# A change to a kernel

A Trainium2 kernel in Tile for eight cores. Each change is traced through the code before it is run; then its result is given, and at the end why.

## The inputs

From the reference program:

~~~python
kernel_name = 'mk_xattn_seq_d2_seqx_r4_6cfafa'
~~~

The reference program's inputs, by name, type and shape, before any split over the cores:

~~~text
x: bfloat16 [16, 256, 512]
ctx_2048: bfloat16 [16, 256, 512]
mask_1x1xSxS2_fc1: bfloat16 [1, 1, 256, 256]
mask_Bx1xSxS2_ff1: bfloat16 [16, 1, 256, 256]
L0_xattn_ln1_s: bfloat16 [512]
L0_xattn_ln1_b: bfloat16 [512]
L0_xattn_w_qkv: bfloat16 [512, 1536]
L0_xattn_b_qkv: bfloat16 [1536]
L0_xattn_w_ao: bfloat16 [512, 512]
L0_xattn_b_ao: bfloat16 [512]
L0_xattn_ln2_s: bfloat16 [512]
L0_xattn_ln2_b: bfloat16 [512]
L0_xattn_w_q: bfloat16 [512, 512]
L0_xattn_b_q: bfloat16 [512]
L0_xattn_w_kv: bfloat16 [512, 1024]
L0_xattn_b_kv: bfloat16 [1024]
L0_xattn_w_co: bfloat16 [512, 512]
L0_xattn_b_co: bfloat16 [512]
L0_xattn_ln3_s: bfloat16 [512]
L0_xattn_ln3_b: bfloat16 [512]
L0_xattn_w1: bfloat16 [512, 2048]
L0_xattn_b1: bfloat16 [2048]
L0_xattn_w2: bfloat16 [2048, 512]
L0_xattn_b2: bfloat16 [512]
L1_xattn_theta_w: bfloat16 [128, 256]
L1_xattn_theta_b: bfloat16 [128]
L1_xattn_phi_w: bfloat16 [128, 256]
L1_xattn_phi_b: bfloat16 [128]
L1_xattn_g_w: bfloat16 [128, 256]
L1_xattn_g_b: bfloat16 [128]
L1_xattn_w_w: bfloat16 [256, 128]
L1_xattn_w_b: bfloat16 [256]
L1_xattn_bn_gamma: bfloat16 [256]
L1_xattn_bn_beta: bfloat16 [256]
L1_xattn_bn_mean: bfloat16 [256]
L1_xattn_bn_var: bfloat16 [256]
~~~

## The kernel

This version passes the check below.

~~~python
import concourse.bass as bass
import concourse.tile as tile
from concourse import mybir
from concourse.masks import make_identity
F32 = mybir.dt.float32
BF = mybir.dt.bfloat16
AF = mybir.ActivationFunctionType
OP = mybir.AluOpType
CORES = ("core_a", "core_b", "hbm")
EPS = 1e-5
SHIFT = 20.0
SCALE = 1.0 / (32.0 ** 0.5)
ROWS = [
    ("L0_xattn_ln1_s", 4), ("L0_xattn_ln1_b", 4), ("L0_xattn_b_qkv", 12),
    ("L0_xattn_ln2_s", 4), ("L0_xattn_ln2_b", 4), ("L0_xattn_b_q", 4), ("L0_xattn_b_kv", 8),
    ("L0_xattn_ln3_s", 4), ("L0_xattn_ln3_b", 4), ("L0_xattn_b1", 16),
    ("L1_xattn_theta_b", 1), ("L1_xattn_w_b", 2), ("L1_xattn_bn_gamma", 2),
    ("L1_xattn_bn_beta", 2), ("L1_xattn_bn_mean", 2), ("L1_xattn_bn_var", 2),
]
def input_shard_spec():
    return {
        "x": (CORES, None, None),
        "ctx_2048": (CORES, None, None),
        "mask_Bx1xSxS2_ff1": (CORES, None, None, None),
    }
def kernel(tc, ins, outs):
    nc = tc.nc
    out = outs[0]
    g = {k.replace("L0_xattn_", "").replace("L1_xattn_", "l1_"): v for k, v in ins.items()}
    with tc.sbuf_pool(name="const", bufs=1) as C, tc.sbuf_pool(name="big", bufs=1) as BIG, tc.sbuf_pool(name="work", bufs=2) as W, \
            tc.psum_pool(name="ps_sc", bufs=2) as PSC, tc.psum_pool(name="ps_cx", bufs=1) as PCX, tc.psum_pool(name="ps_dn", bufs=1) as PDN, \
            tc.psum_pool(name="ps_pj", bufs=2) as PPJ:
        def pj(dt=F32, w=512):
            return PPJ.tile([128, w], dt, name="pj", tag="pj")
        nc.scalar.preload_act_table_set("natural_log_exp_and_others")
        x_sb = C.tile([128, 4, 512], BF, name="x_sb")
        xv = ins["x"].rearrange("b (t p) h -> p b t h", p=128)
        for b in range(2):
            nc.sync.dma_start(out=x_sb[:, 2 * b:2 * b + 2, :], in_=xv[:, b])
        rofs = {}
        rows = []
        for gi_, names in enumerate((ROWS[:3], ROWS[3:])):
            rt = C.tile([128, 128], BF, name=f"rows{gi_}")
            nc.gpsimd.memset(rt[:], 0.0)
            r = 0
            for nm, n in names:
                rofs[nm.replace("L0_xattn_", "").replace("L1_xattn_", "l1_")] = (gi_, r)
                if gi_ == 0:
                    nc.scalar.dma_start(out=rt[r:r + n, :], in_=ins[nm].rearrange("(j p) -> j p", p=128))
                r += n
            rows.append(rt)
        def kview(nm):
            return g[nm].rearrange("(k p) n -> p k n", p=128)
        w_qkv = BIG.tile([128, 4, 1536], BF, name="w_qkv", tag="b0")
        for c in range(3):
            nc.sync.dma_start(out=w_qkv[:, :, c * 512:(c + 1) * 512], in_=kview("w_qkv")[:, :, c * 512:(c + 1) * 512])
        m1_nat = C.tile([128, 2, 256], BF, name="m1_nat")
        nc.sync.dma_start(out=m1_nat[:], in_=ins["mask_1x1xSxS2_fc1"].rearrange("a b (t p) k -> p (a b t) k", p=128))
        for nm, n in ROWS[3:]:
            gi_, r = rofs[nm.replace("L0_xattn_", "").replace("L1_xattn_", "l1_")]
            nc.sync.dma_start(out=rows[1][r:r + n, :], in_=ins[nm].rearrange("(j p) -> j p", p=128))
        c_sb = C.tile([128, 4, 512], BF, name="c_sb")
        nc.sync.dma_start(out=c_sb[:], in_=ins["ctx_2048"].rearrange("b (t p) h -> p (b t) h", p=128))
        wA = BIG.tile([128, 4, 2048], BF, name="wA", tag="b1")
        w_kv, w_ao, w_q = wA[:, :, 0:1024], wA[:, :, 1024:1536], wA[:, :, 1536:2048]
        nc.sync.dma_start(out=w_kv, in_=kview("w_kv"))
        nc.sync.dma_start(out=w_ao, in_=kview("w_ao"))
        bc = {}
        for nm, n in (("b_ao", 512), ("b_co", 512), ("b2", 512)):
            t = C.tile([128, n], BF, name="bc_" + nm)
            nc.sync.dma_start(out=t[:], in_=g[nm].rearrange("(a n) -> a n", a=1).broadcast_to([128, n]))
            bc[nm] = t
        mB_nat = C.tile([128, 4, 256], BF, name="mB_nat")
        nc.sync.dma_start(out=mB_nat[:], in_=ins["mask_Bx1xSxS2_ff1"].rearrange("a b (t p) k -> p (a b t) k", p=128))
        nc.sync.dma_start(out=w_q, in_=kview("w_q"))
        w_co = C.tile([128, 4, 512], BF, name="w_co")
        nc.sync.dma_start(out=w_co[:], in_=kview("w_co"))
        bpg = C.tile([128, 256], BF, name="bpg")
        nc.sync.dma_start(out=bpg[:, 0:128], in_=g["l1_phi_b"].rearrange("(a n) -> a n", a=1).broadcast_to([128, 128]))
        nc.sync.dma_start(out=bpg[:, 128:256], in_=g["l1_g_b"].rearrange("(a n) -> a n", a=1).broadcast_to([128, 128]))
        pgw = C.tile([128, 2, 256], BF, name="pgw")
        nc.sync.dma_start(out=pgw[:, 0, :], in_=g["l1_phi_w"][:, :])
        nc.sync.dma_start(out=pgw[:, 1, :], in_=g["l1_g_w"][:, :])
        th_w = C.tile([128, 256], BF, name="th_w")
        nc.sync.dma_start(out=th_w[:], in_=g["l1_theta_w"][:, :])
        ww = C.tile([128, 2, 128], BF, name="ww")
        nc.sync.dma_start(out=ww[:], in_=g["l1_w_w"].rearrange("(t p) c -> p t c", p=128))
        w1 = C.tile([128, 4, 2048], BF, name="w1")
        for c in range(2):
            nc.sync.dma_start(out=w1[:, :, c * 1024:(c + 1) * 1024], in_=kview("w1")[:, :, c * 1024:(c + 1) * 1024])
        w2 = C.tile([128, 16, 512], BF, name="w2")
        for c in range(2):
            nc.sync.dma_start(out=w2[:, c * 8:(c + 1) * 8, :], in_=kview("w2")[:, c * 8:(c + 1) * 8, :])
        ident = C.tile([128, 128], BF, name="ident")
        make_identity(nc, ident[:])
        ones128 = C.tile([128, 128], BF, name="ones128")
        nc.vector.memset(ones128[:], 1.0)
        epsc = C.tile([128, 1], F32, name="epsc")
        nc.vector.memset(epsc[:], EPS)
        vts = [C.tile([128, 128], F32, name=f"vt{i}") for i in range(2)]
        def load_vt(i):
            ps = pj(BF, 1024)
            nc.tensor.transpose(ps[:, 0:128], rows[i][:], ident[:])
            nc.vector.tensor_copy(vts[i][:], ps[:, 0:128])
        def vcol(nm, j=0, n=1):
            gi, o = rofs[nm]
            return vts[gi][:, o + j:o + j + n]
        def ln_stats(src, tiles):
            n = len(tiles)
            st = W.tile([128, n, 6], F32, name="ln_st", tag="st")
            mv = W.tile([128, n, 2], F32, name="ln_mv", tag="mv")
            rs = W.tile([128, n, 1], F32, name="ln_rs", tag="rs")
            for i, t in enumerate(tiles):
                nc.vector.bn_stats(st[:, i, :], src[:, t, :])
                nc.vector.bn_aggr(mv[:, i, :], st[:, i, :])
            nc.scalar.activation(rs[:], mv[:, :, 1:2], AF.Ln, bias=epsc[:, 0:1])
            nc.scalar.activation(rs[:], rs[:], AF.Exp, scale=-0.5)
            return mv, rs
        def ln_apply(src, tiles, mvrs):
            mv, rs = mvrs
            xn = W.tile([128, len(tiles), 512], BF, name="ln_xn", tag="xn")
            for i, t in enumerate(tiles):
                nc.vector.tensor_scalar(xn[:, i, :], src[:, t, :], mv[:, i, 0:1], rs[:, i, :],
                                        op0=OP.subtract, op1=OP.mult)
            return xn
        def ln_T(xn, dst, tok0, s_nm, b_nm):
            ps = pj(BF, 1024)
            for j in range(4):
                for i in range(2):
                    o = j * 256 + i * 128
                    nc.tensor.transpose(ps[:, o:o + 128], xn[:, i, j * 128:(j + 1) * 128], ident[:])
            for j in range(4):
                nc.vector.tensor_scalar(dst[:, j, tok0:tok0 + 256], ps[:, j * 256:(j + 1) * 256],
                                        vcol(s_nm, j), vcol(b_nm, j), op0=OP.mult, op1=OP.add)
        xT = W.tile([128, 4, 512], BF, name="xT", tag="xT")
        sts = [ln_stats(x_sb, [2 * b, 2 * b + 1]) for b in range(2)]
        xns = [ln_apply(x_sb, [2 * b, 2 * b + 1], sts[b]) for b in range(2)]
        load_vt(0)
        for b in range(2):
            ln_T(xns[b], xT, b * 256, "ln1_s", "ln1_b")
        mT_self = C.tile([128, 2, 256], BF, name="mT_self")
        mT_x = C.tile([128, 2, 2, 256], BF, name="mT_x")
        def mask_T(nat, t0, dst):
            ps = pj(BF, 1024)
            for kt in range(2):
                for qt in range(2):
                    nc.tensor.transpose(ps[:, kt * 256 + qt * 128:kt * 256 + qt * 128 + 128],
                                        nat[:, t0 + qt, kt * 128:(kt + 1) * 128], ident[:])
            nc.vector.tensor_copy(dst, ps[:, 0:512].rearrange("p (k q) -> p k q", k=2))
        qT = C.tile([128, 4, 512], BF, name="qT")
        kT = C.tile([128, 4, 512], BF, name="kT")
        v = C.tile([128, 4, 512], BF, name="v")
        q2T = C.tile([128, 4, 512], BF, name="q2T")
        k2T = C.tile([128, 4, 512], BF, name="k2T")
        v2 = C.tile([128, 4, 512], BF, name="v2")
        def projT(dst, m, w, c0, src, t0, n, bias, eng):
            ps = pj()
            for k in range(4):
                nc.tensor.matmul(ps[:, 0:n], lhsT=w[:, k, c0:c0 + 128], rhs=src[:, k, t0:t0 + n],
                                 start=(k == 0), stop=(k == 3))
            if eng == "act":
                nc.scalar.activation(dst[:, m, t0:t0 + n], ps[:, 0:n], AF.Identity, bias=bias)
            else:
                nc.vector.tensor_scalar(dst[:, m, t0:t0 + n], ps[:, 0:n], bias, None, op0=OP.add)
        def projN(dst, tt, w, c0, src, eng):
            ps = pj()
            for k in range(4):
                nc.tensor.matmul(ps[:], lhsT=src[:, k, tt * 128:(tt + 1) * 128], rhs=w[:, k, c0:c0 + 512],
                                 start=(k == 0), stop=(k == 3))
            if eng == "act":
                nc.scalar.activation(dst[:, tt, :], ps[:], AF.Copy)
            else:
                nc.vector.tensor_copy(dst[:, tt, :], ps[:])
        chk = C.tile([128, 8], F32, name="chk")
        shift = C.tile([128, 1], F32, name="shift")
        nc.vector.memset(shift[:], -SHIFT)
        onehot = C.tile([128, 4, 32], BF, name="onehot")
        nc.vector.memset(onehot[:], 0.0)
        nc.vector.memset(onehot[:, 0, :], 1.0)
        nc.vector.memset(onehot[:, 0, 1:4], 0.0)
        for j in range(1, 4):
            nc.vector.memset(onehot[:, j, j:j + 1], 1.0)
        sel = C.tile([128, 4, 128], BF, name="sel")
        for j in range(4):
            nc.vector.tensor_copy(sel[:, j, :].rearrange("p (h d) -> p h d", h=4),
                                  ident[:].rearrange("p (h d) -> p h d", h=4)[:, :, j:j + 1].broadcast_to([128, 4, 32]))
        cnt = {"u": 0, "g": 0}
        pend = []
        def flush():
            todo, pend[:] = list(pend), []
            for f in todo:
                f()
        def attn(b, q, k, vv, mT, ctxT):
            num = W.tile([128, 4, 256], F32, name="num", tag="num")
            den = PDN.tile([128, 512], F32, name="den", tag="den")
            def pv(hg, P):
                cx = PCX.tile([128, 512], F32, name="cx", tag="cx")
                for kt in range(2):
                    for h in range(4):
                        nc.tensor.matmul(cx[32 * h:32 * h + 32, 0:256],
                                         lhsT=vv[:, b * 2 + kt, hg * 128 + h * 32:hg * 128 + h * 32 + 32],
                                         rhs=P[:, h, kt, :], start=(kt == 0), stop=(kt == 1),
                                         tile_position=(0, 32 * h))
                for kt in range(2):
                    for h in range(4):
                        nc.tensor.matmul(den[32 * h:32 * h + 32, 0:256], lhsT=onehot[:, hg, :],
                                         rhs=P[:, h, kt, :], start=(hg == 0 and kt == 0),
                                         stop=(hg == 3 and kt == 1), tile_position=(0, 32 * h))
                nc.scalar.activation(num[:, hg, :], cx[:, 0:256], AF.Copy)
                if hg == 3:
                    pend.append(fin1)
            def fin1():
                gi = cnt["g"]
                cnt["g"] += 1
                rc = W.tile([128, 256], F32, name="rc", tag="rc")
                nc.vector.reciprocal(rc[:], den[:, 0:256])
                rcb = W.tile([128, 256], BF, name="rcb", tag="rcb")
                nc.scalar.activation(rcb[:], rc[:], AF.Copy, accum_out=chk[:, 2 * gi:2 * gi + 1])
                junk = W.tile([128, 256], BF, name="junk", tag="junk")
                nc.scalar.activation(junk[:], den[:, 0:256], AF.Copy, accum_out=chk[:, 2 * gi + 1:2 * gi + 2])
                pend.append(lambda: fin2(rcb))
            def fin2(rcb):
                for h2 in range(2):
                    ps = pj()
                    for j in range(2):
                        nc.tensor.matmul(ps[:, j * 256:(j + 1) * 256], lhsT=sel[:, 2 * h2 + j, :], rhs=rcb[:],
                                         start=True, stop=True)
                    nc.vector.tensor_tensor(ctxT[:, 2 * h2:2 * h2 + 2, b * 256:(b + 1) * 256],
                                            ps[:].rearrange("p (j q) -> p j q", j=2), num[:, 2 * h2:2 * h2 + 2, :],
                                            op=OP.mult)
            for hg in range(4):
                P = W.tile([128, 4, 2, 256], BF, name="P", tag="P", bufs=3)
                for pr in range(2):
                    sc = PSC.tile([128, 2, 512], F32, name="sc", tag="sc")
                    for kt in range(2):
                        for i in range(2):
                            h0 = 32 * (2 * pr + i)
                            nc.tensor.matmul(sc[:, i, kt * 256:(kt + 1) * 256],
                                             lhsT=k[h0:h0 + 32, hg, b * 256 + kt * 128:b * 256 + kt * 128 + 128],
                                             rhs=q[h0:h0 + 32, hg, b * 256:b * 256 + 256],
                                             start=True, stop=True)
                    u = cnt["u"]
                    cnt["u"] += 1
                    Pv = P[:, 2 * pr:2 * pr + 2, :, :].rearrange("p h k q -> p h (k q)")
                    nc.scalar.activation(Pv, sc[:], AF.Exp, scale=SCALE, bias=shift[:, 0:1])
                    yield
                    mb = mT.rearrange("p (o k) q -> p o (k q)", o=1).broadcast_to([128, 2, 512])
                    nc.vector.tensor_tensor(Pv, Pv, mb, op=OP.mult)
                    flush()
                pend.append(lambda hg=hg, P=P: pv(hg, P))
        def weave(main, slots):
            slots = list(slots)
            for i, _ in enumerate(main):
                for f in (slots[i] if i < len(slots) else []):
                    f[1]()
            for sl in slots[i + 1:]:
                for f in sl:
                    f[1]()
        def fold_bias(w, bname, voff, out_bc):
            br = W.tile([128, 4, 128], BF, name="br", tag="br")
            for k in range(4):
                nc.gpsimd.tensor_scalar(br[:, k, :], ones128[:], vcol(voff[0], voff[1] + k), None, op0=OP.mult)
            ps = pj()
            for k in range(4):
                nc.tensor.matmul(ps[:], lhsT=br[:, k, :], rhs=w[:, k, :], start=(k == 0), stop=(k == 3))
            nc.vector.tensor_tensor(out_bc[:], ps[:], bc[bname][:], op=OP.add)
        ctxT = C.tile([128, 4, 512], BF, name="ctxT")
        ctx2T = C.tile([128, 4, 512], BF, name="ctx2T")
        bao = C.tile([128, 512], BF, name="bao")
        bco = C.tile([128, 512], BF, name="bco")
        x1 = C.tile([128, 4, 512], BF, name="x1")
        x1T = W.tile([128, 4, 512], BF, name="x1T", tag="xT")
        x2T = W.tile([128, 4, 512], BF, name="x2T", tag="xT")
        cT = C.tile([128, 4, 512], BF, name="cT")
        def out_proj_tt(src, w, res, dst, tt):
            ps = pj()
            for k in range(4):
                nc.tensor.matmul(ps[:], lhsT=src[:, k, tt * 128:(tt + 1) * 128], rhs=w[:, k, :],
                                 start=(k == 0), stop=(k == 3))
            nc.vector.tensor_tensor(dst[:, tt, :], ps[:], res[:, tt, :], op=OP.add)
        def add_bias(dst, src, bcast, b):
            nc.gpsimd.tensor_tensor(dst[:, 2 * b:2 * b + 2, :], src[:, 2 * b:2 * b + 2, :],
                                    bcast[:].rearrange("p (o n) -> p o n", o=1).broadcast_to([128, 2, 512]), op=OP.add)
        def post_chain(b, src, w, res, dst, xT_, s_nm, b_nm, bcast):
            st = {}
            tl = [2 * b, 2 * b + 1]
            def norm():
                st["x"] = ln_apply(dst, tl, st["s"])
                add_bias(dst, dst, bcast, b)
            return [
                (520, lambda: out_proj_tt(src, w, res, dst, tl[0])),
                (520, lambda: out_proj_tt(src, w, res, dst, tl[1])),
                (0, lambda: st.__setitem__("s", ln_stats(dst, tl))),
                (0, norm),
                (900, lambda: ln_T(st["x"], xT_, b * 256, s_nm, b_nm)),
            ]
        def proj_list(ms, *args):
            return [(130 * 4 * args[5] // 256, lambda m=m: projT(args[0], m, args[1], args[2] + m * 128, args[3], args[4], args[5],
                                                       vcol(args[6], args[7] + m), args[8])) for m in ms]
        def cT_part(j0):
            ps = pj(BF, 1024)
            for jj in range(2):
                for t in range(4):
                    nc.tensor.transpose(ps[:, jj * 512 + t * 128:jj * 512 + t * 128 + 128],
                                        c_sb[:, t, (j0 + jj) * 128:(j0 + jj + 1) * 128], ident[:])
            nc.vector.tensor_copy(cT[:, j0:j0 + 2, :], ps[:].rearrange("p (j t) -> p j t", j=2))
        hT = C.tile([128, 16, 512], BF, name="hT")
        def mlp1(b):
            t0 = b * 256
            for f in range(16):
                ps = pj()
                for k in range(4):
                    nc.tensor.matmul(ps[:, 0:256], lhsT=w1[:, k, f * 128:(f + 1) * 128], rhs=x2T[:, k, t0:t0 + 256],
                                     start=(k == 0), stop=(k == 3))
                nc.scalar.activation(hT[:, f, t0:t0 + 256], ps[:, 0:256], AF.Gelu_apprx_tanh, bias=vcol("b1", f))
                yield
        def mlp2(b, n0=0, n=512):
            for tt in (2 * b, 2 * b + 1):
                ps = pj()
                for f in range(16):
                    nc.tensor.matmul(ps[:, 0:n], lhsT=hT[:, f, tt * 128:(tt + 1) * 128], rhs=w2[:, f, n0:n0 + n],
                                     start=(f == 0), stop=(f == 15))
                nc.vector.tensor_tensor(x1[:, tt, n0:n0 + n], ps[:, 0:n], x1[:, tt, n0:n0 + n], op=OP.add)
        pgT = C.tile([128, 2, 256], BF, name="pgT")
        wwT = C.tile([128, 256], BF, name="wwT")
        bns = C.tile([128, 2], F32, name="bns")
        cst = C.tile([128, 2], F32, name="cst")
        thb = C.tile([128, 1], BF, name="thb")
        AT = C.tile([128, 2, 2, 256], BF, name="AT")
        ob = C.tile([128, 2, 2], F32, name="ob")
        def l1_weights():
            ps = pj(BF, 1024)
            for ct in range(2):
                for w in range(2):
                    nc.tensor.transpose(ps[:, ct * 256 + w * 128:ct * 256 + w * 128 + 128],
                                        pgw[:, w, ct * 128:(ct + 1) * 128], ident[:])
            nc.vector.tensor_copy(pgT[:], ps[:, 0:512].rearrange("p (c o) -> p c o", c=2))
            nc.scalar.activation(bns[:], vcol("l1_bn_var", 0, 2), AF.Ln, bias=epsc[:, 0:1])
            nc.scalar.activation(bns[:], bns[:], AF.Exp, scale=-0.5)
            nc.vector.tensor_tensor(bns[:], bns[:], vcol("l1_bn_gamma", 0, 2), op=OP.mult)
            nc.vector.tensor_tensor(cst[:], vcol("l1_w_b", 0, 2), vcol("l1_bn_mean", 0, 2), op=OP.subtract)
            nc.vector.tensor_tensor(cst[:], cst[:], bns[:], op=OP.mult)
            nc.vector.tensor_tensor(cst[:], cst[:], vcol("l1_bn_beta", 0, 2), op=OP.add)
            nc.vector.tensor_copy(thb[:], vcol("l1_theta_b"))
            wws = C.tile([128, 2, 128], BF, name="wws")
            for t in range(2):
                nc.vector.tensor_scalar(wws[:, t, :], ww[:, t, :], bns[:, t:t + 1], None, op0=OP.mult)
            ps = pj(BF, 1024)
            for t in range(2):
                nc.tensor.transpose(ps[:, t * 128:(t + 1) * 128], wws[:, t, :], ident[:])
            nc.vector.tensor_copy(wwT[:], ps[:, 0:256])
        def l1_ctx(b):
            st = {}
            def pgm(m2):
                if m2 == 0:
                    st["pg"] = W.tile([128, 4, 256], BF, name="pg", tag="pg")
                pg = st["pg"]
                ps = pj()
                for mm in range(2):
                    m = m2 * 2 + mm
                    for ct in range(2):
                        nc.tensor.matmul(ps[:, mm * 256:(mm + 1) * 256],
                                         lhsT=c_sb[:, 2 * b + ct, m * 128:(m + 1) * 128], rhs=pgT[:, ct, :],
                                         start=(ct == 0), stop=(ct == 1))
                nc.vector.tensor_tensor(pg[:, m2 * 2:m2 * 2 + 2, :], ps[:].rearrange("p (m o) -> p m o", m=2),
                                        bpg[:].rearrange("p (a o) -> p a o", a=1).broadcast_to([128, 2, 256]), op=OP.add)
            def mt():
                pg = st["pg"]
                ps = pj()
                for m in range(4):
                    nc.tensor.matmul(ps[:, 0:128], lhsT=pg[:, m, 128:256], rhs=pg[:, m, 0:128],
                                     start=(m == 0), stop=(m == 3))
                st["MT"] = W.tile([128, 128], BF, name="MT", tag="MT")
                nc.vector.tensor_scalar(st["MT"][:], ps[:, 0:128], 1.0 / 512.0, None, op0=OP.mult)
            def uu():
                ps = pj()
                nc.tensor.matmul(ps[:, 0:256], lhsT=st["MT"][:], rhs=wwT[:], start=True, stop=True)
                st["U"] = W.tile([128, 256], BF, name="U", tag="U")
                nc.vector.tensor_copy(st["U"][:], ps[:, 0:256])
            def at():
                U = st["U"]
                ps = pj()
                for t in range(2):
                    nc.tensor.matmul(ps[:, t * 256:(t + 1) * 256], lhsT=th_w[:, t * 128:(t + 1) * 128], rhs=U[:],
                                     start=True, stop=True)
                nc.vector.tensor_copy(AT[:, b, :, :], ps[:].rearrange("p (t o) -> p t o", t=2))
                ps = pj()
                for t in range(2):
                    nc.tensor.matmul(ps[:, t:t + 1], lhsT=U[:, t * 128:(t + 1) * 128], rhs=thb[:], start=True, stop=True)
                nc.vector.tensor_tensor(ob[:, b, :], ps[:, 0:2], cst[:], op=OP.add)
            return [(520, lambda: pgm(0)), (520, lambda: pgm(1)), (250, mt), (130, uu), (350, at)]
        ev = [None]
        def final(b, n0, n):
            if n0 == 0:
                ev[0] = BIG.tile([128, 512 // n, 8, 2, n], BF, name=f"every{b}", tag=f"b{b}")
            every = ev[0][:, n0 // n]
            y = W.tile([128, 2, n], BF, name="y", tag="y")
            for t in range(2):
                ps = pj()
                for ct in range(2):
                    nc.tensor.matmul(ps[:, 0:n], lhsT=AT[:, b, ct, t * 128:(t + 1) * 128], rhs=x1[:, 2 * b + ct, n0:n0 + n],
                                     start=(ct == 0), stop=(ct == 1))
                nc.vector.scalar_tensor_tensor(y[:, t, :], ps[:, 0:n], ob[:, b, t:t + 1], x1[:, 2 * b + t, n0:n0 + n],
                                               op0=OP.add, op1=OP.add)
            with tc.collective(replica_groups=[list(range(8))], shared_outs=[every], sems=1) as cc:
                (recv,) = cc.sems
                cc.remote_dma_broadcast_einops(every.rearrange("p r t n -> p r (t n)"),
                                               y[:].rearrange("p t n -> p (t n)"),
                                               remote_sem=recv, repeat="R p f -> S p R f")
                cc.wait_inc(recv, 16, acquire=[every])
            ov = out.rearrange("(r b) (t p) n -> b r t p n", b=2, p=128)[b]
            for rr in range(8):
                nc.sync.dma_start(out=ov[rr].rearrange("t p n -> p t n")[:, :, n0:n0 + n], in_=every[:, rr, :, :])
        def pT(dst, m, c0, bias, eng):
            return (1040, lambda: projT(dst, m, w_qkv, c0 + m * 128, xT, 0, 512, bias, eng))
        def pN(dst, tt, w, c0, src, eng):
            return (1040, lambda: projN(dst, tt, w, c0, src, eng))
        ET = mybir.EngineType
        with tc.manual_schedule(engines={ET.PE, ET.Activation, ET.DVE, ET.Pool}):
            qk = []
            for m in range(4):
                qk.append(pT(qT, m, 0, vcol("b_qkv", m), "act"))
                qk.append(pT(kT, m, 512, vcol("b_qkv", 4 + m), "dve"))
            vs = [pN(v, tt, w_qkv, 1024, xT, "act" if tt % 2 else "dve") for tt in range(4)]
            for f in qk[:2]:
                f[1]()
            mask_T(m1_nat, 0, mT_self[:])
            load_vt(1)
            x1T = W.tile([128, 4, 512], BF, name="x1T", tag="xT")
            kv = [(900, lambda: cT_part(0)), (900, lambda: cT_part(2))]
            kv += [(1040, lambda m=m: projT(k2T, m, w_kv, m * 128, cT, 0, 512, vcol("b_kv", m), "act")) for m in range(4)]
            kv += [pN(v2, tt, w_kv, 512, cT, "act" if tt % 2 else "dve") for tt in range(4)]
            def xres(b):
                add_bias(x_sb, x_sb, bao, b)
            Q, K = qk[0::2], qk[1::2]
            weave(attn(0, qT, kT, v, mT_self[:], ctxT),
                  [[Q[1], vs[0]], [K[1], vs[1]], [Q[2]], [K[2]], [Q[3]], [K[3]], [vs[2]], [vs[3]]])
            chA = post_chain(0, ctxT, w_ao, x_sb, x1, x1T, "ln2_s", "ln2_b", bco)
            q2A = [(520, lambda m=m: projT(q2T, m, w_q, m * 128, x1T, 0, 256, vcol("b_q", m), "act")) for m in range(4)]
            fao = (1040, lambda: fold_bias(w_ao, "b_ao", ("b_qkv", 8), bao))
            fco = (1040, lambda: fold_bias(w_co, "b_co", ("b_kv", 4), bco))
            weave(attn(1, qT, kT, v, mT_self[:], ctxT),
                  [[fao, (0, lambda: xres(0)), (0, lambda: xres(1)), kv[0]], [kv[1]], [fco], [chA[0], chA[1], chA[2]],
                   [chA[3], kv[2], kv[3]], [chA[4]], q2A[:2], q2A[2:]])
            for b in range(2):
                mask_T(mB_nat, 2 * b, mT_x[:, b, :, :])
            chB = post_chain(1, ctxT, w_ao, x_sb, x1, x1T, "ln2_s", "ln2_b", bco)
            q2B = [(520, lambda m=m: projT(q2T, m, w_q, m * 128, x1T, 256, 256, vcol("b_q", m), "act")) for m in range(4)]
            l0 = l1_ctx(0)
            l1 = l1_ctx(1)
            weave(attn(0, q2T, k2T, v2, mT_x[:, 0, :, :], ctx2T),
                  [[kv[6]], [kv[7]], [kv[4]], [chB[0], chB[1], chB[2]], [chB[3], kv[5]], [chB[4]], q2B[:2] + [(700, l1_weights)], q2B[2:]])
            x2T = W.tile([128, 4, 512], BF, name="x2T", tag="xT")
            chA = post_chain(0, ctx2T, w_co, x1, x1, x2T, "ln3_s", "ln3_b", bc["b2"])
            weave(attn(1, q2T, k2T, v2, mT_x[:, 1, :, :], ctx2T),
                  [[kv[8]], [kv[9]], [l0[0], l0[1]], [chA[0], chA[1], chA[2]], [chA[3], l0[2], l1[0]], [chA[4], l0[3]],
                   [l1[1], l0[4]], [l1[2], l1[3]]])
            chB = post_chain(1, ctx2T, w_co, x1, x1, x2T, "ln3_s", "ln3_b", bc["b2"])
            m1a = mlp1(0)
            flush()
            l1[4][1]()
            next(m1a)
            flush()
            next(m1a)
            next(m1a)
            flush()
            weave(m1a, [[chB[0]], [], [chB[1]], [], [chB[2]], [chB[3]], [], [], [chB[4]]])
            mlp2(0)
            final(0, 0, 512)
            for _ in mlp1(1):
                pass
            mlp2(1, 0, 256)
            final(1, 0, 256)
            mlp2(1, 256, 256)
            final(1, 256, 256)
~~~

## The check

Each version is built for the chip and then run in the instruction-level simulator with its race detector on. The run must end, and the outputs must be finite and agree with the reference within bounds. A version can fail by a data race, a semaphore race, a deadlock, NaN or inf, wrong values, a read of memory that it has not written, or a refusal by the build. The simulator fills memory that was never written with NaN and refuses most reads of bytes that still belong to an earlier tile. Tile gives a tile its slot at its first write; tiles of one tag take their slots in the order in which the code first writes them, while other ready work may be reordered; a deadlock over slots is found when the kernel is built.

## Change 1, to the kernel above

~~~diff
--- before.py
+++ after.py
@@ -97,6 +97,8 @@
         nc.vector.memset(ones128[:], 1.0)
         epsc = C.tile([128, 1], F32, name="epsc")
         nc.vector.memset(epsc[:], EPS)
+        mhalf = C.tile([128, 2], F32, name="mhalf")
+        nc.gpsimd.memset(mhalf[:], -0.5)
         vts = [C.tile([128, 128], F32, name=f"vt{i}") for i in range(2)]
         def load_vt(i):
             ps = pj(BF, 1024)
@@ -113,8 +115,8 @@
             for i, t in enumerate(tiles):
                 nc.vector.bn_stats(st[:, i, :], src[:, t, :])
                 nc.vector.bn_aggr(mv[:, i, :], st[:, i, :])
-            nc.scalar.activation(rs[:], mv[:, :, 1:2], AF.Ln, bias=epsc[:, 0:1])
-            nc.scalar.activation(rs[:], rs[:], AF.Exp, scale=-0.5)
+            nc.gpsimd.tensor_scalar(rs[:], mv[:, :, 1:2], EPS, None, op0=OP.add)
+            nc.gpsimd.tensor_tensor(rs[:], rs[:], mhalf[:, 0:n].rearrange("p (n o) -> p n o", o=1), op=OP.pow)
             return mv, rs
         def ln_apply(src, tiles, mvrs):
             mv, rs = mvrs
@@ -130,14 +132,16 @@
                     o = j * 256 + i * 128
                     nc.tensor.transpose(ps[:, o:o + 128], xn[:, i, j * 128:(j + 1) * 128], ident[:])
             for j in range(4):
-                nc.vector.tensor_scalar(dst[:, j, tok0:tok0 + 256], ps[:, j * 256:(j + 1) * 256],
-                                        vcol(s_nm, j), vcol(b_nm, j), op0=OP.mult, op1=OP.add)
+                if j % 2:
+                    nc.scalar.activation(dst[:, j, tok0:tok0 + 256], ps[:, j * 256:(j + 1) * 256], AF.Identity,
+                                         scale=vcol(s_nm, j), bias=vcol(b_nm, j))
+                else:
+                    nc.vector.tensor_scalar(dst[:, j, tok0:tok0 + 256], ps[:, j * 256:(j + 1) * 256],
+                                            vcol(s_nm, j), vcol(b_nm, j), op0=OP.mult, op1=OP.add)
         xT = W.tile([128, 4, 512], BF, name="xT", tag="xT")
-        sts = [ln_stats(x_sb, [2 * b, 2 * b + 1]) for b in range(2)]
-        xns = [ln_apply(x_sb, [2 * b, 2 * b + 1], sts[b]) for b in range(2)]
         load_vt(0)
         for b in range(2):
-            ln_T(xns[b], xT, b * 256, "ln1_s", "ln1_b")
+            ln_T(ln_apply(x_sb, [2 * b, 2 * b + 1], ln_stats(x_sb, [2 * b, 2 * b + 1])), xT, b * 256, "ln1_s", "ln1_b")
         mT_self = C.tile([128, 2, 256], BF, name="mT_self")
         mT_x = C.tile([128, 2, 2, 256], BF, name="mT_x")
         def mask_T(nat, t0, dst):
@@ -185,9 +189,9 @@
             nc.vector.tensor_copy(sel[:, j, :].rearrange("p (h d) -> p h d", h=4),
                                   ident[:].rearrange("p (h d) -> p h d", h=4)[:, :, j:j + 1].broadcast_to([128, 4, 32]))
         cnt = {"u": 0, "g": 0}
-        pend = []
-        def flush():
-            todo, pend[:] = list(pend), []
+        pend, pend2 = [], []
+        def flush(lst):
+            todo, lst[:] = list(lst), []
             for f in todo:
                 f()
         def attn(b, q, k, vv, mT, ctxT):
@@ -208,7 +212,7 @@
                                          stop=(hg == 3 and kt == 1), tile_position=(0, 32 * h))
                 nc.scalar.activation(num[:, hg, :], cx[:, 0:256], AF.Copy)
                 if hg == 3:
-                    pend.append(fin1)
+                    fin1()
             def fin1():
                 gi = cnt["g"]
                 cnt["g"] += 1
@@ -218,7 +222,7 @@
                 nc.scalar.activation(rcb[:], rc[:], AF.Copy, accum_out=chk[:, 2 * gi:2 * gi + 1])
                 junk = W.tile([128, 256], BF, name="junk", tag="junk")
                 nc.scalar.activation(junk[:], den[:, 0:256], AF.Copy, accum_out=chk[:, 2 * gi + 1:2 * gi + 2])
-                pend.append(lambda: fin2(rcb))
+                pend2.append(lambda: fin2(rcb))
             def fin2(rcb):
                 for h2 in range(2):
                     ps = pj()
@@ -230,36 +234,34 @@
                                             op=OP.mult)
             for hg in range(4):
                 P = W.tile([128, 4, 2, 256], BF, name="P", tag="P", bufs=3)
+                scs = [PSC.tile([128, 2, 512], F32, name="sc", tag="sc") for _ in range(2)]
+                for kt in range(2):
+                    for h in range(4):
+                        nc.tensor.matmul(scs[h // 2][:, h % 2, kt * 256:(kt + 1) * 256],
+                                         lhsT=k[32 * h:32 * h + 32, hg, b * 256 + kt * 128:b * 256 + kt * 128 + 128],
+                                         rhs=q[32 * h:32 * h + 32, hg, b * 256:b * 256 + 256],
+                                         start=True, stop=True)
+                Pv = [P[:, 2 * pr:2 * pr + 2, :, :].rearrange("p h k q -> p h (k q)") for pr in range(2)]
                 for pr in range(2):
-                    sc = PSC.tile([128, 2, 512], F32, name="sc", tag="sc")
-                    for kt in range(2):
-                        for i in range(2):
-                            h0 = 32 * (2 * pr + i)
-                            nc.tensor.matmul(sc[:, i, kt * 256:(kt + 1) * 256],
-                                             lhsT=k[h0:h0 + 32, hg, b * 256 + kt * 128:b * 256 + kt * 128 + 128],
-                                             rhs=q[h0:h0 + 32, hg, b * 256:b * 256 + 256],
-                                             start=True, stop=True)
-                    u = cnt["u"]
-                    cnt["u"] += 1
-                    Pv = P[:, 2 * pr:2 * pr + 2, :, :].rearrange("p h k q -> p h (k q)")
-                    nc.scalar.activation(Pv, sc[:], AF.Exp, scale=SCALE, bias=shift[:, 0:1])
-                    yield
-                    mb = mT.rearrange("p (o k) q -> p o (k q)", o=1).broadcast_to([128, 2, 512])
-                    nc.vector.tensor_tensor(Pv, Pv, mb, op=OP.mult)
-                    flush()
+                    nc.scalar.activation(Pv[pr], scs[pr][:], AF.Exp, scale=SCALE, bias=shift[:, 0:1])
+                flush(pend2)
+                yield "dve"
+                mb = mT.rearrange("p (o k) q -> p o (k q)", o=1).broadcast_to([128, 2, 512])
+                for pr in range(2):
+                    nc.vector.tensor_tensor(Pv[pr], Pv[pr], mb, op=OP.mult)
+                flush(pend)
+                yield "act"
                 pend.append(lambda hg=hg, P=P: pv(hg, P))
         def weave(main, slots):
-            slots = list(slots)
-            for i, _ in enumerate(main):
-                for f in (slots[i] if i < len(slots) else []):
-                    f[1]()
-            for sl in slots[i + 1:]:
-                for f in sl:
-                    f[1]()
-        def fold_bias(w, bname, voff, out_bc):
+            for i, eng in enumerate(main):
+                for f in slots[i]:
+                    f(eng)
+        def make_br(voff):
             br = W.tile([128, 4, 128], BF, name="br", tag="br")
             for k in range(4):
                 nc.gpsimd.tensor_scalar(br[:, k, :], ones128[:], vcol(voff[0], voff[1] + k), None, op0=OP.mult)
+            return br
+        def fold_bias(w, bname, br, out_bc):
             ps = pj()
             for k in range(4):
                 nc.tensor.matmul(ps[:], lhsT=br[:, k, :], rhs=w[:, k, :], start=(k == 0), stop=(k == 3))
@@ -288,15 +290,12 @@
                 st["x"] = ln_apply(dst, tl, st["s"])
                 add_bias(dst, dst, bcast, b)
             return [
-                (520, lambda: out_proj_tt(src, w, res, dst, tl[0])),
-                (520, lambda: out_proj_tt(src, w, res, dst, tl[1])),
-                (0, lambda: st.__setitem__("s", ln_stats(dst, tl))),
-                (0, norm),
-                (900, lambda: ln_T(st["x"], xT_, b * 256, s_nm, b_nm)),
+                lambda e: out_proj_tt(src, w, res, dst, tl[0]),
+                lambda e: out_proj_tt(src, w, res, dst, tl[1]),
+                lambda e: st.__setitem__("s", ln_stats(dst, tl)),
+                lambda e: norm(),
+                lambda e: ln_T(st["x"], xT_, b * 256, s_nm, b_nm),
             ]
-        def proj_list(ms, *args):
-            return [(130 * 4 * args[5] // 256, lambda m=m: projT(args[0], m, args[1], args[2] + m * 128, args[3], args[4], args[5],
-                                                       vcol(args[6], args[7] + m), args[8])) for m in ms]
         def cT_part(j0):
             ps = pj(BF, 1024)
             for jj in range(2):
@@ -388,7 +387,7 @@
                 for t in range(2):
                     nc.tensor.matmul(ps[:, t:t + 1], lhsT=U[:, t * 128:(t + 1) * 128], rhs=thb[:], start=True, stop=True)
                 nc.vector.tensor_tensor(ob[:, b, :], ps[:, 0:2], cst[:], op=OP.add)
-            return [(520, lambda: pgm(0)), (520, lambda: pgm(1)), (250, mt), (130, uu), (350, at)]
+            return [lambda e: pgm(0), lambda e: pgm(1), lambda e: mt(), lambda e: uu(), lambda e: at()]
         ev = [None]
         def final(b, n0, n):
             if n0 == 0:
@@ -411,60 +410,63 @@
             ov = out.rearrange("(r b) (t p) n -> b r t p n", b=2, p=128)[b]
             for rr in range(8):
                 nc.sync.dma_start(out=ov[rr].rearrange("t p n -> p t n")[:, :, n0:n0 + n], in_=every[:, rr, :, :])
-        def pT(dst, m, c0, bias, eng):
-            return (1040, lambda: projT(dst, m, w_qkv, c0 + m * 128, xT, 0, 512, bias, eng))
-        def pN(dst, tt, w, c0, src, eng):
-            return (1040, lambda: projN(dst, tt, w, c0, src, eng))
+        def pT(dst, m, w, c0, src, t0, n, bias):
+            return lambda e: projT(dst, m, w, c0 + m * 128, src, t0, n, bias, e)
+        def pN(dst, tt, w, c0, src):
+            return lambda e: projN(dst, tt, w, c0, src, e)
         ET = mybir.EngineType
         with tc.manual_schedule(engines={ET.PE, ET.Activation, ET.DVE, ET.Pool}):
-            qk = []
-            for m in range(4):
-                qk.append(pT(qT, m, 0, vcol("b_qkv", m), "act"))
-                qk.append(pT(kT, m, 512, vcol("b_qkv", 4 + m), "dve"))
-            vs = [pN(v, tt, w_qkv, 1024, xT, "act" if tt % 2 else "dve") for tt in range(4)]
-            for f in qk[:2]:
-                f[1]()
+            def Q(m, t0=0, n=512):
+                return pT(qT, m, w_qkv, 0, xT, t0, n, vcol("b_qkv", m))
+            def K(m, t0=0, n=512):
+                return pT(kT, m, w_qkv, 512, xT, t0, n, vcol("b_qkv", 4 + m))
+            V = [pN(v, tt, w_qkv, 1024, xT) for tt in range(4)]
+            Q(0, 0, 256)("act")
+            K(0, 0, 256)("dve")
             mask_T(m1_nat, 0, mT_self[:])
             load_vt(1)
+            br_ao, br_co = make_br(("b_qkv", 8)), make_br(("b_kv", 4))
             x1T = W.tile([128, 4, 512], BF, name="x1T", tag="xT")
-            kv = [(900, lambda: cT_part(0)), (900, lambda: cT_part(2))]
-            kv += [(1040, lambda m=m: projT(k2T, m, w_kv, m * 128, cT, 0, 512, vcol("b_kv", m), "act")) for m in range(4)]
-            kv += [pN(v2, tt, w_kv, 512, cT, "act" if tt % 2 else "dve") for tt in range(4)]
-            def xres(b):
-                add_bias(x_sb, x_sb, bao, b)
-            Q, K = qk[0::2], qk[1::2]
+            K2 = [pT(k2T, m, w_kv, 0, cT, 0, 512, vcol("b_kv", m)) for m in range(4)]
+            V2 = [pN(v2, tt, w_kv, 512, cT) for tt in range(4)]
+            cT0, cT2 = (lambda e: cT_part(0)), (lambda e: cT_part(2))
+            def fao(e):
+                fold_bias(w_ao, "b_ao", br_ao, bao)
+                add_bias(x_sb, x_sb, bao, 0)
+                add_bias(x_sb, x_sb, bao, 1)
+            def fco(e):
+                fold_bias(w_co, "b_co", br_co, bco)
+            def mx(b):
+                return lambda e: mask_T(mB_nat, 2 * b, mT_x[:, b, :, :])
             weave(attn(0, qT, kT, v, mT_self[:], ctxT),
-                  [[Q[1], vs[0]], [K[1], vs[1]], [Q[2]], [K[2]], [Q[3]], [K[3]], [vs[2]], [vs[3]]])
+                  [[Q(1), K(1)], [V[0]], [V[1], Q(2)], [K(2)], [Q(3), Q(0, 256, 256)], [K(3)], [V[2], K(0, 256, 256)], [V[3]]])
             chA = post_chain(0, ctxT, w_ao, x_sb, x1, x1T, "ln2_s", "ln2_b", bco)
-            q2A = [(520, lambda m=m: projT(q2T, m, w_q, m * 128, x1T, 0, 256, vcol("b_q", m), "act")) for m in range(4)]
-            fao = (1040, lambda: fold_bias(w_ao, "b_ao", ("b_qkv", 8), bao))
-            fco = (1040, lambda: fold_bias(w_co, "b_co", ("b_kv", 4), bco))
+            q2A = [pT(q2T, m, w_q, 0, x1T, 0, 256, vcol("b_q", m)) for m in range(4)]
             weave(attn(1, qT, kT, v, mT_self[:], ctxT),
-                  [[fao, (0, lambda: xres(0)), (0, lambda: xres(1)), kv[0]], [kv[1]], [fco], [chA[0], chA[1], chA[2]],
-                   [chA[3], kv[2], kv[3]], [chA[4]], q2A[:2], q2A[2:]])
-            for b in range(2):
-                mask_T(mB_nat, 2 * b, mT_x[:, b, :, :])
+                  [[fao, cT0], [cT2, fco], [K2[0]], chA[0:4], [K2[1], mx(0), mx(1)], [chA[4]], [V2[0]], q2A])
             chB = post_chain(1, ctxT, w_ao, x_sb, x1, x1T, "ln2_s", "ln2_b", bco)
-            q2B = [(520, lambda m=m: projT(q2T, m, w_q, m * 128, x1T, 256, 256, vcol("b_q", m), "act")) for m in range(4)]
+            q2B = [pT(q2T, m, w_q, 0, x1T, 256, 256, vcol("b_q", m)) for m in range(4)]
             l0 = l1_ctx(0)
             l1 = l1_ctx(1)
             weave(attn(0, q2T, k2T, v2, mT_x[:, 0, :, :], ctx2T),
-                  [[kv[6]], [kv[7]], [kv[4]], [chB[0], chB[1], chB[2]], [chB[3], kv[5]], [chB[4]], q2B[:2] + [(700, l1_weights)], q2B[2:]])
+                  [[V2[1]], [K2[2]], [K2[3]], chB[0:4], [V2[2], V2[3]], [chB[4]], [lambda e: l1_weights(), l0[0]], q2B])
             x2T = W.tile([128, 4, 512], BF, name="x2T", tag="xT")
             chA = post_chain(0, ctx2T, w_co, x1, x1, x2T, "ln3_s", "ln3_b", bc["b2"])
             weave(attn(1, q2T, k2T, v2, mT_x[:, 1, :, :], ctx2T),
-                  [[kv[8]], [kv[9]], [l0[0], l0[1]], [chA[0], chA[1], chA[2]], [chA[3], l0[2], l1[0]], [chA[4], l0[3]],
-                   [l1[1], l0[4]], [l1[2], l1[3]]])
+                  [[l0[1], l1[0]], [l1[1]], [l0[2], l1[2]], chA[0:4], [l0[3], l1[3], l0[4]], [chA[4]], [l1[4]], []])
             chB = post_chain(1, ctx2T, w_co, x1, x1, x2T, "ln3_s", "ln3_b", bc["b2"])
             m1a = mlp1(0)
-            flush()
-            l1[4][1]()
             next(m1a)
-            flush()
+            flush(pend)
             next(m1a)
             next(m1a)
-            flush()
-            weave(m1a, [[chB[0]], [], [chB[1]], [], [chB[2]], [chB[3]], [], [], [chB[4]]])
+            next(m1a)
+            next(m1a)
+            flush(pend2)
+            mm = {6: chB[0:1], 7: chB[1:4], 12: chB[4:5]}
+            for i, _ in enumerate(m1a):
+                for f in mm.get(i, []):
+                    f("dve")
             mlp2(0)
             final(0, 0, 512)
             for _ in mlp1(1):
~~~

### Trace

1. The hunks, in the diff's order.
 - `mhalf` [128,2] F32, a Pool memset to -0.5.
 - `ln_stats`: Ln/Exp on ScalarE becomes Pool add EPS, then Pool pow.
 - `ln_T`: odd j goes to ScalarE Identity with scale and bias columns.
 - The first layer norm becomes one chain per b.
 - `pend` splits into `pend`/`pend2`, and `fin1` runs inside `pv`.
 - `attn`: both `sc` tiles come first with kt outer, and the yields become "dve" and "act".
 - `weave`: slots are called with the engine name, and the trailing loop is gone.
 - `fold_bias`: `make_br` is split out.
 - `post_chain` and `l1_ctx` return lambdas; `proj_list` is removed.
 - Schedule: new slot lists, Q/K for m=0 split into halves, and the MLP tail driven by a dictionary `mm`.

2. Pool statistics. `mv[:, :, 1:2]` is [128,n,1], `rs` is [128,n,1], and `mhalf[:, 0:n]` rearranged is [128,n,1]; n is always 2. All of these are in SBUF, so the rule that GpSimd cannot touch PSUM is kept. `mhalf` is written in full before the first `ln_stats`. (var+EPS)^-0.5 is the same quantity as Exp(-0.5·Ln(var+EPS)). The Trainium skill does not list pow for this engine, so a small doubt remains there.

3. `ln_T` on two engines. `ps` is one bank (1024 bf16 = 2 KiB). VectorE reads j=0,2 and ScalarE reads j=1,3 of that bank. Could they collide? The Trainium skill's PSUM page says reads against reads on one bank and quadrant collide too, but Tile's bank tracker serializes two engines on one bank of a tensor. `vcol` gives F32 [128,1] columns from `vts`, written by `load_vt(0)` before the first `ln_T`. For ln2 and ln3, `load_vt(1)` precedes the weaves. This one closes.

4. Scores. `scs[h // 2][:, h % 2, ...]` puts heads 0..3 in four separate 2 KiB banks, and head h reads row group 32h. Each row tile has its own bank for both kt values, so adjacent row tiles do not share one. PSUM totals 4 (sc) + 1 + 1 + 2 = 8 banks, unchanged.

5. `attn` over its eight yields. At hg=0 the order is scores, two Exps, `flush(pend2)`, yield 0, mask, `flush(pend)`, yield 1, then append pv(0). pv(0) runs at hg=1 between yields 2 and 3. pv(3) stays in `pend` after the generator ends and runs in the next attention between yields 0 and 1. `fin1` then reads the old `den`, and `fin2` is flushed at hg=1 before yield 2. The new `den` is first written in pv(0) after yield 2, behind the old one's reads. `chA[0:4]` sits in slot 3, after `fin2` has written `ctxT`. `num` and `rcb` have two slots each. No slot cycle appears here.

6. `weave` now indexes `slots[i]` directly. Each of the four lists has eight entries, so i=0..7 is in range and nothing is left over for the removed trailing loop.

7. First self attention. hg=0 reads columns 0:256 of m=0, made by `Q(0, 0, 256)` and `K(0, 0, 256)`. hg=1 needs Q(1) and K(1), from slot 0. pv(0) needs v[0] and v[1], from slots 1 and 2. hg=2 needs slots 2 and 3; hg=3 needs slots 4 and 5. The second attention's hg=0 needs columns 256:512 of m=0, from slots 4 and 6, and v[2], v[3], from slots 6 and 7. All are issued before their reads.

8. Second attention. fao (slot 0) makes `bao` and adds it to `x_sb` before chA in slot 3. fco (slot 1) makes `bco` before `norm`. cT0 and cT2 precede K2[0]. q2A in slot 7 follows chA[4] in slot 5. For the cross attention, b=0, K2[0] and K2[1] exist, K2[2] and K2[3] come in slots 1 and 2 before hg=2 and hg=3, and V2[0] and V2[1] come before pv(0). q2B in slot 7 follows chB[4] in slot 5. `mT_x` is written in the second attention, slot 4.

9. Last attention. `l1_weights` and l0[0] precede it. The order l0[1], l1[0], l1[1], l0[2], l1[2], l0[3], l1[3], l0[4], l1[4] respects pg → MT → U → AT, and two slots per tag suffice. chA[4] (slot 5) writes `x2T[:, :, 0:256]`.

10. MLP tail, counted by hand. `mlp1` has `for f in range(16)` with one yield per f, so 16 yields. Before the loop, `next(m1a)` stands once ahead of `flush(pend)`, and four times between it and `flush(pend2)`: the two kept lines and two added ones. Five yields are used, f=0..4. `for i, _ in enumerate(m1a)` then has f=5..15, which is 11 trips, i=0..10.

11. `mm = {6: chB[0:1], 7: chB[1:4], 12: chB[4:5]}`. At i=6 `out_proj_tt` runs for the first token tile; at i=7 the second one, the statistics and `norm` run. Is key 12 reached? The last i is 10, so `mm.get(12, [])` is never evaluated. The old `weave` ended with `for sl in slots[i + 1:]`, which would have run a leftover entry, but this loop has no such tail and the name `chB` is not used again. So chB[4], that is `ln_T(st["x"], xT_, b * 256, s_nm, b_nm)` with b=1, is never issued.

12. What that leaves unwritten. `x2T` is written only by the two ln3 chains. chA[4] covers columns 0:256; columns 256:512 have no writer. `for _ in mlp1(1)` has t0=256 and reads `rhs=x2T[:, k, t0:t0 + 256]` in its first matmul. `x2T` shares tag "xT" with `xT` and the live `x1T`, with bufs=2, so it takes a slot whose upper half was last written under an earlier tile. The bytes read were never written under `x2T`. Could another `x2T` supply them? The earlier `W.tile` named `x2T` is never written, and the closure sees the reassigned one. The read stands unsupported on every schedule.

13. Other remaining places: `fin2` for the last attention is flushed before i=6, so chB[0] has its `ctx2T`. `mlp2(0)` follows all 16 f. These close.

14. Ranking. The missing ln3 transpose for batch 1 is certain on every schedule, since it is a matter of trace-time counting. The pow on Pool is only a slight doubt about the build. No race, semaphore fault or slot cycle was found. The forecast is a refused read of the half of `x2T` that nothing wrote, at the first matmul of `mlp1(1)`.

Verdict before the run: it reads memory that it has not written, or goes out of bounds (chance of passing: 3 in 100).

### Result

The version read memory that it had not written, or went out of bounds.

~~~text
concourse.bass_interp.WorkerFailure: Worker process crashed during simulation: 1 (exit code 1), 2 (exit code 1), 3 (exit code 1), 4 (exit code 1), 5 (exit code 1), 6 (exit code 1), 7 (exit code 1), 8 (exit code 1)
Worker 1 raised RuntimeError: Attempt to read data for sbuf tensor x2T_1046 (id: 99) accessed memory that's potentially conflicting with
- xT_190 (line 141, id: 30)
(The other workers' errors are in this exception's `raised`, and on stderr.)
~~~

## Trying a fix

Steps 10 to 12 found this: key 12 exceeds the last `i`, 10, so chB[4] is never issued. The reader is `x2T_1046`; `xT_190` is the earlier "xT"-tag tile whose bytes still occupy the unwritten columns 256:512 read by `mlp1(1)`.

~~~diff
--- before.py
+++ after.py
@@ -464,5 +464,5 @@
             next(m1a)
             flush(pend2)
-            mm = {6: chB[0:1], 7: chB[1:4], 12: chB[4:5]}
+            mm = {6: chB[0:1], 7: chB[1:4], 10: chB[4:5]}
             for i, _ in enumerate(m1a):
                 for f in mm.get(i, []):
~~~

Key 10 is the last of eleven trips, after `norm` at 7 and before `mlp1(1)`, so `ln_T` writes columns 256:512 of `x2T` before they are read. No PSUM bank is added, and the transposes use one of the two rotating `pj` slots. The remaining doubt is a second fault hidden by the early stop, such as wrong values from Pool's pow or a race around the collectives. Chance of passing: 91 in 100.

The patched version passed the check.

The pass confirms that a reachable key for chB[4] gives `mlp1(1)` its input. It does not prove every hunk, none being tested alone; the patched version was not run on a chip. The patch cures the fault and adds no order beyond a place in the trips. Key 10 queues the transposes behind all of `mlp1(0)`, while key 8 or 9 would leave later f work after them.

## Why change 1 failed

The deciding rule, from the code, is that `mm.get(i, [])` silently drops the work of a key beyond the last trip. In the passing kernel three `next` calls left 13 trips and chB[4] stood in slot 8, so it was reached; had it not been, the old `weave` ran leftover slots.

A chip would be harmed (not run): by the code, the batch-1 MLP would take first-layer-norm data as its input.

The trace in hindsight. The deciding steps were 10 and 11, and step 12 named the reader and the unwritten half. Step 12 has false words, "the live `x1T`": the last readers of `x1T`, the q2B projections, are issued in slot 7 of the third `weave`, before the first write of `x2T` in the fourth. The finding is untouched, since `x2T` takes the slot of `xT`. The doubt over pow on Pool is settled for build and simulator: the patched version keeps those lines and passed.

To carry over. When work is hung on trip numbers of a partly consumed generator, recount the trips left after every `next` and check that each key is reached, above all when a helper that ran leftover slots is replaced by a plain lookup.
